# A change to a kernel

A Trainium2 kernel in Tile. Each change is traced through the code before it is run; then its result is given, and at the end why.

## The inputs

From the reference program:

~~~python
kernel_name = 'mk_cond_seq_d2_seqx_r2_c47fb6'
~~~

The reference program's inputs, by name, type and shape:

~~~text
x: float32 [32, 128, 512]
cond_1024: float32 [32, 512]
mask_BxS_bk0: bool [32, 128]
L0_cond_ada_w: float32 [512, 1536]
L0_cond_ada_b: float32 [1536]
L0_cond_ssm_w1: float32 [512, 512]
L0_cond_ssm_b1: float32 [512]
L0_cond_ssm_w2: float32 [512, 512]
L0_cond_ssm_b2: float32 [512]
L0_cond_bwd_w1: float32 [512, 512]
L0_cond_bwd_b1: float32 [512]
L0_cond_bwd_w2: float32 [512, 512]
L0_cond_bwd_b2: float32 [512]
L0_cond_ffada_w: float32 [512, 1536]
L0_cond_ffada_b: float32 [1536]
L0_cond_ff_w1: float32 [512, 1024]
L0_cond_ff_b1: float32 [1024]
L0_cond_ff_w2: float32 [1024, 512]
L0_cond_ff_b2: float32 [512]
L1_cond_ln1_w: float32 [512]
L1_cond_ln1_b: float32 [512]
L1_cond_ln2_w: float32 [512]
L1_cond_ln2_b: float32 [512]
L1_cond_wq: float32 [512, 512]
L1_cond_bq: float32 [512]
L1_cond_wk: float32 [512, 512]
L1_cond_bk: float32 [512]
L1_cond_wv: float32 [512, 512]
L1_cond_bv: float32 [512]
L1_cond_wo: float32 [512, 512]
L1_cond_bo: float32 [512]
L1_cond_wt_attn: float32 [512, 1024]
L1_cond_bt_attn: float32 [1024]
L1_cond_wt_ffn: float32 [512, 1024]
L1_cond_bt_ffn: float32 [1024]
L1_cond_w1: float32 [512, 2048]
L1_cond_b1: float32 [2048]
L1_cond_w2: float32 [2048, 512]
L1_cond_b2: float32 [512]
~~~

## The kernel

This version passes the check below. Parts that the changes do not touch are left out, as marked.

~~~python
import math
from contextlib import ExitStack
import concourse.bass as bass
import concourse.tile as tile
from concourse import mybir
from concourse.masks import make_identity
from concourse._compat import with_exitstack
F32 = mybir.dt.float32
FPR = mybir.dt.float32r
I32 = mybir.dt.int32
BF16 = mybir.dt.bfloat16
U8 = mybir.dt.uint8
U32 = mybir.dt.uint32
AF = mybir.ActivationFunctionType
ALU = mybir.AluOpType
AX = mybir.AxisListType
PSUM = bass.MemoryType.PSUM
DRAM = bass.MemoryType.DRAM
B, S, D = 32, 128, 512
NH, HD = 16, 32
EARLY = 6
LAG = 2
NOSLOT = 8192.0
@with_exitstack
def tile_kernel(ctx: ExitStack, tc: tile.TileContext, a: dict, out: bass.AP):
    nc = tc.nc
    P = 128
    cp = ctx.enter_context(tc.tile_pool(name="const", bufs=1))
    wp = ctx.enter_context(tc.tile_pool(name="w", bufs=40))
    rawp = ctx.enter_context(tc.tile_pool(name="raw", bufs=4))
    xp = ctx.enter_context(tc.tile_pool(name="x", bufs=8))
    sp = ctx.enter_context(tc.tile_pool(name="tmp", bufs=2))
    sm = ctx.enter_context(tc.tile_pool(name="small", bufs=3))
    dp = ctx.enter_context(tc.tile_pool(name="dram", bufs=1, space=DRAM))
    psy = ctx.enter_context(tc.tile_pool(name="psy", bufs=4, space=PSUM))
    psh = ctx.enter_context(tc.tile_pool(name="psh", bufs=2, space=PSUM))
    pst = ctx.enter_context(tc.tile_pool(name="pst", bufs=2, space=PSUM))
    uid = [0]
    mark = {}
    NOSYNC = mybir.DependencyInfo(mybir.DependencyClass.NoSync, mybir.DependencyReason.DATA)
    SYNC = mybir.DependencyInfo(mybir.DependencyClass.Sync, mybir.DependencyReason.DATA)
    def nm(s):
        uid[0] += 1
        return f"{s}_{uid[0]}"
    x_src = [a["x"][b] for b in range(B)]
    def load_x(src, b):
        t = xp.tile([P, D], F32, tag="x", name=nm("x"))
        nc.sync.dma_start(t, src[b])
        return t
    ident = cp.tile([P, P], F32, name="ident")
    make_identity(nc, ident)
    cond = sp.tile([P, D], F32, tag="xh", name="cond")
    nc.sync.dma_start(cond[:B, :], a["cond_1024"])
    abc = tc.alloc_tile_pool(name="abc", bufs=1, reuse_waits="tile")
    mrow = abc.tile([B, P // 4], I32, name="mrow")
    nc.scalar.dma_start(mrow, a["mask_BxS_bk0"])
    mrowf = abc.tile([B, P], F32, name="mrowf")
    nc.vector.tensor_copy(mrowf, mrow.bitcast(U8))
    ones = abc.tile([P, P], F32, name="ones")
    nc.vector.memset(ones, 1.0)
    upper = abc.tile([P, P], F32, name="upper")
    nc.gpsimd.affine_select(upper, ones, pattern=[[1, P]], compare_op=ALU.is_ge, fill=0.0, base=0,
                            channel_multiplier=-1)
    upper_s = abc.tile([B, B], F32, name="upper_s")
    nc.gpsimd.affine_select(upper_s, ones[:B, :B], pattern=[[1, B]], compare_op=ALU.is_ge, fill=0.0, base=-1,
                            channel_multiplier=-1)
    iota_i = sp.tile([P, 4, P], I32, tag="nf", name="iota_i", bufs=3)[:, 0, :]
    nc.gpsimd.iota(iota_i, pattern=[[1, P]], base=0, channel_multiplier=0)
    iota128 = abc.tile([P, P], F32, name="iota128")
    nc.vector.tensor_copy(iota128, iota_i)
    seg_i = abc.tile([P, 2, 4], I32, name="seg_i")
    nc.gpsimd.iota(seg_i, pattern=[[1, 2], [2, 4]], base=0, channel_multiplier=0)
    seg8 = abc.tile([P, 2, 4], F32, name="seg8")
    nc.vector.tensor_copy(seg8, seg_i)
    tok_i = abc.tile([P, 2, B], I32, name="tok_i")
    nc.gpsimd.iota(tok_i[:, 0, :], pattern=[[0, B]], base=0, channel_multiplier=1)
    nc.gpsimd.iota(tok_i[:, 1, :], pattern=[[1, B]], base=0, channel_multiplier=0)
    tok_sb = abc.tile([P, 2, B], BF16, name="tok_sb")
# ... lines 79 to 84 left out
    COL = {}
# ... lines 86 to 89 left out
    cols = cp.tile([P, nvec], F32, name="cols")
    def load_vecs():
        vrow = abc.tile([P, P], F32, name="vrow")
        for name, n in vec_rows:
            nc.sync.dma_start(vrow[COL[name] : COL[name] + n, :], a[name].rearrange("(n p) -> n p", p=P))
        pt = pst.tile([P, 4, P], F32, tag="t", name=nm("pt"))
        nc.tensor.transpose(pt[:, 0, :nvec], vrow[:nvec, :], ident[:nvec, :nvec])
        nc.vector.tensor_copy(cols, pt[:, 0, :nvec])
    last_row = [None]
    def row_bcast(pool, name, tag):
        t = pool.tile([P, D], F32, tag=tag, name=nm("row"), bufs=1)
        last_row[0] = nc.sync.dma_start(t, a[name].unsqueeze(0).to_broadcast([P, D]))
        return t
    mT = pst.tile([P, 4, P], F32, tag="t", name=nm("pt"))
    mTw = nc.tensor.transpose(mT[:, 0, :B], mrowf, ident[:B, :B])
    sil = sp.tile([P, D], F32, tag="xh", name="sil")
    nc.scalar.activation(sil[:B, :], cond[:B, :], AF.Silu)
    sT = cp.tile([P, 4, B], F32, name="sT")
    tT = cp.tile([P, 4, B], F32, name="tT")
    for src, dst in ((sil, sT), (cond, tT)):
        pt = pst.tile([P, 4, P], F32, tag="t", name=nm("pt"))
        for c in range(4):
            with tc.issue_after(mTw.ins):
                nc.tensor.transpose(pt[:, c, :B], src[:B, c * P : (c + 1) * P], ident[:B, :B])
        nc.vector.tensor_copy(dst, pt[:, :, :B])
    last_load = [None]
    def load_raw(src, kc, pool=None, tag="raw"):
        t = (pool or rawp).tile([P, D], F32, tag=tag, name=nm("raw"))
        last_load[0] = nc.sync.dma_start(t, src[kc * P : (kc + 1) * P, :])
        return t
    def ada_load(part, pool=None, tag="raw", wide=False):
        wn, _, _, cb = part
        src = a[wn][:, cb * D : (cb + 1) * D]
        if not wide:
            return [load_raw(src, kc, pool, tag) for kc in range(4)]
        t = pool.tile([P, 4, D], F32, tag=tag, name=nm("raw"))
        last_load[0] = nc.sync.dma_start(t, src.rearrange("(k p) n -> p k n", p=P))
        return [t[:, kc, :] for kc in range(4)]
    def ada_bias(parts):
        brow = sp.tile([P, D], F32, tag="xh", name=nm("brow"))
        for j, (wn, bn, lt, cb) in enumerate(parts):
            last_row[0] = nc.sync.dma_start(
                brow[32 * j : 32 * j + 32, :],
                a[bn][cb * D : (cb + 1) * D].unsqueeze(0).to_broadcast([32, D]),
            )
        return brow
    def ada_mm(parts, ws, steps=None, ps=None):
        if ps is None:
            ps = psy.tile([P, D], F32, tag="y", name=nm("ada"))
        for j, kc in steps or [(j, kc) for j in range(len(parts)) for kc in range(4)]:
            nc.tensor.matmul(
                ps[32 * j : 32 * j + 32, :], parts[j][2][:, kc, :], ws[j][kc],
                start=(kc == 0), stop=(kc == 3), tile_position=(0, 32 * j),
            )
        return ps
    def ada_emb(ps, brow, n, emb=None):
        if emb is None:
            emb = sp.tile([P, D], F32, tag="o", name=nm("emb"), bufs=3)
        nc.vector.tensor_tensor(emb[: 32 * n, :], ps[: 32 * n, :], brow[: 32 * n, :], ALU.add)
        return emb
    def ada_cols(emb, n):
        pt = pst.tile([P, 4, P], F32, tag="t", name=nm("pt"))
        for c in range(4):
            nc.tensor.transpose(
                pt[:, c, : 32 * n], emb[: 32 * n, c * P : (c + 1) * P], ident[: 32 * n, : 32 * n]
            )
        return pt
    def l0_cols(emb, key):
        pt = ada_cols(emb, 3)
        sc = cp.tile([P, 4, B], F32, name="sc" + key)
        sh = cp.tile([P, 4, B], F32, name="sh" + key)
        nc.vector.tensor_scalar_add(sc, pt[:, :, 0:32], 1.0)
        nc.vector.tensor_copy(sh, pt[:, :, 32:64])
        g = dp.tile([B, D], F32, name="gate" + key)
        nc.sync.dma_start(g, emb[64:96, :])
        return sc, sh, g
    L1_ADA = [
        ("L1_cond_wt_attn", "L1_cond_bt_attn", tT, 0), ("L1_cond_wt_attn", "L1_cond_bt_attn", tT, 1),
        ("L1_cond_wt_ffn", "L1_cond_bt_ffn", tT, 0), ("L1_cond_wt_ffn", "L1_cond_bt_ffn", tT, 1),
    ]
    def l1_cols(emb):
        pt = ada_cols(emb, 4)
        res = []
        for i, (wn, bn) in enumerate((("L1_cond_ln1_w", "L1_cond_ln1_b"), ("L1_cond_ln2_w", "L1_cond_ln2_b"))):
            sc1 = sm.tile([P, 4, B], F32, tag="sc1", name=nm("sc1"), bufs=2)
            nc.vector.tensor_scalar_add(sc1, pt[:, :, 64 * i + 32 : 64 * i + 64], 1.0)
            sc = cp.tile([P, 4, B], F32, name=f"scL{i}")
            sh = cp.tile([P, 4, B], F32, name=f"shL{i}")
            wcol = cols[:, COL[wn] : COL[wn] + 4].unsqueeze(2).to_broadcast([P, 4, B])
            bcol = cols[:, COL[bn] : COL[bn] + 4].unsqueeze(2).to_broadcast([P, 4, B])
            nc.vector.tensor_tensor(sc, sc1, wcol, ALU.mult)
            nc.vector.tensor_tensor(sc1, sc1, bcol, ALU.mult)
            nc.vector.tensor_tensor(sh, sc1, pt[:, :, 64 * i : 64 * i + 32], ALU.add)
            res.append((sc, sh))
        return res
    def prep(src, pool=None, tag="w", eng=None, after=None):
        pool = pool or wp
        res = []
        def gen():
            for kc in range(4):
                raw = load_raw(src, kc)
                if after is not None:
                    tc.add_manual_dep(last_load[0].ins, after.ins.name, SYNC, reason="after the gathers")
                hi = pool.tile([P, D], FPR, tag=tag, name=nm("whi"))
                lo = pool.tile([P, D], FPR, tag=tag, name=nm("wlo"))
                nc.scalar.copy(hi, raw)
                (eng or nc.vector).tensor_tensor(lo, raw, hi.bitcast(F32), ALU.subtract)
                res.append((hi, lo))
                yield
        return res, gen()
    def run(g):
        for _ in g:
            pass
    def stats_ops(xs, eps):
        n = len(xs)
        st = sm.tile([P, n, 6], F32, tag=f"st{n}", name=nm("st"))
        mv = sm.tile([P, n, 2], F32, tag=f"mv{n}", name=nm("mv"))
        v = sm.tile([P, n], F32, tag=f"v{n}", name=nm("v"))
        nmean = sm.tile([P, n], F32, tag=f"nm{n}", name=nm("nmean"))
        yi = sm.tile([P, n], I32, tag=f"yi{n}", name=nm("yi"))
        y = yi.bitcast(F32)
        w = sm.tile([P, n], F32, tag=f"nw{n}", name=nm("nw"))
        def ops():
            for i in range(n):
                yield nc.vector.bn_stats(st[:, i, :], xs[i])
                yield nc.vector.bn_aggr(mv[:, i, :], st[:, i, :])
            yield nc.vector.tensor_scalar_add(v, mv[:, :, 1], eps)
            yield nc.vector.tensor_scalar_mul(nmean, mv[:, :, 0], -1.0)
            yield nc.vector.tensor_scalar(yi, v.bitcast(I32), 1, None, ALU.logical_shift_right)
            yield nc.vector.tensor_scalar(yi, yi, -1, 0x5F3759DF, ALU.mult, ALU.add)
            for _ in range(3):
                yield nc.vector.tensor_tensor(w, y, y, ALU.mult)
                yield nc.vector.scalar_tensor_tensor(w, w, -0.5, v, ALU.mult, ALU.mult)
                yield nc.vector.scalar_tensor_tensor(y, w, 1.5, y, ALU.add, ALU.mult)
        return nmean, y, ops()
    def ln_stats(xs, eps):
        nmean, y, ops = stats_ops(xs, eps)
        run(ops)
        return nmean, y
    def in_order(*gens):
        prev = None
        for g, k in gens:
            for _ in range(k):
                i = next(g)
                if prev is not None:
                    tc.add_manual_dep(i.ins, prev.ins.name, NOSYNC, reason="an order that hides latencies")
                prev = i
    def ln(xs, b0, sc, sh, eps, nh, nl, eng=None):
        n = len(xs)
        nmean, y = ln_stats(xs, eps)
        yield
        for i in range(n):
            b = b0 + i
            xh = sp.tile([P, D], F32, tag="xh", name=nm("xh"))
            (eng or nc.gpsimd).tensor_scalar(xh, xs[i], nmean[:, i : i + 1], y[:, i : i + 1], ALU.add, ALU.mult)
            pt = pst.tile([P, 4, P], F32, tag="t", name=nm("pt"))
            for c in range(4):
                nc.tensor.transpose(pt[:, c, :], xh[:, c * P : (c + 1) * P], ident)
            nf = sp.tile([P, 4, P], F32, tag="nf", name=nm("nf"), bufs=3)
            for c in range(4):
                mark["nf"] = nc.scalar.activation(
                    nf[:, c, :], pt[:, c, :], AF.Identity, scale=sc[:, c, b : b + 1], bias=sh[:, c, b : b + 1]
                )
            tok = slice(i * P, (i + 1) * P)
            nc.vector.tensor_copy(nh[:, :, tok], nf)
            mark["nl"] = nc.vector.tensor_tensor(nl[:, :, tok], nf, nh[:, :, tok].bitcast(F32), ALU.subtract)
            yield
    def mlp_chunks(hp, TB, nh, nl, w1, gelu, bcol, parts=1):
        hs = {}
        def chunk(m, pool=psh, tag="h"):
            ph = pool.tile([P, TB], F32, tag=tag, name=nm("ph"))
            u, ms = w1(m // 4), slice((m % 4) * P, (m % 4) * P + P)
            np_ = 1 if m else parts
            for q in range(np_):
                tq = slice(q * TB // np_, (q + 1) * TB // np_)
                n = 0
                for kc in range(4):
                    whi, wlo = u[kc]
                    for l, rr in ((whi, nh), (whi, nl), (wlo, nh)):
                        nc.tensor.matmul(ph[:, tq], l[:, ms], rr[:, kc, tq], start=(n == 0), stop=(n == 11))
                        n += 1
            g = hp.tile([P, TB], F32, tag="g", name=nm("g"), bufs=2)
            mark["gelu"] = nc.scalar.activation(g, ph, gelu, bias=cols[:, bcol[m] : bcol[m] + 1])
            g2 = hp.tile([P, 2, TB], FPR, tag="g2", name=nm("g2"), bufs=4)
# ... lines 274 to 278 left out
    def mlp(TB, chunks, w2, nmc, hooks):
        nb = TB // P
        chunk, hs = chunks
        ys = [psy.tile([P, D], F32, tag="y", name=nm("y")) for _ in range(nb)]
# ... lines 283 to 301 left out
        return ys
    def store(dst, t):
        nc.sync.dma_start(dst, t)
    def colrange(name, n):
        return list(range(COL[name], COL[name] + n))
    abn = [
        tc.alloc_tile_pool(name="abn0", bufs=1, side="right", reuse_waits="tile"),
        tc.alloc_tile_pool(name="abn1", bufs=1, reuse_waits="tile"),
    ]
    abh = tc.alloc_tile_pool(name="abh", bufs=2, reuse_waits="tile")
    def new_n(pool, TB):
        return (
            pool.tile([P, 4, TB], FPR, tag="nh", name=nm("nh")),
            pool.tile([P, 4, TB], FPR, tag="nl", name=nm("nl")),
        )
    mcol = abc.tile([P, B], F32, name="mcol")
    nc.vector.tensor_copy(mcol, mT[:, 0, :B])
    rtot = sm.tile([B, 1], F32, tag="rtot", name="rtot", bufs=1)
    nc.vector.tensor_reduce(rtot, mrowf, AX.X, ALU.add)
    rtb = sp.tile([P, D], F32, tag="xh", name="rtb")[:B, :P]
    nc.vector.tensor_copy(rtb, rtot.to_broadcast([B, P]))
    pp = psh.tile([P, D], F32, tag="h", name=nm("pos"))
    nc.tensor.matmul(pp[:, :B], upper, mcol, start=True, stop=False)
    nc.tensor.matmul(pp[:, :B], rtb, upper_s, start=False, stop=True)
    pn = psh.tile([P, D], F32, tag="h", name=nm("cnt"))
    cntw = nc.tensor.matmul(pn[:, :1], rtb, ones[:B, :1], start=True, stop=True)
    cnt = abc.tile([P, 1], I32, name="cnt")
    nc.vector.tensor_copy(cnt, pn[:, :1])
    slot = abc.tile([P, B], F32, name="slot")
    nc.vector.scalar_tensor_tensor(slot, pp[:, :B], -1.0 - NOSLOT, mcol, ALU.add, ALU.mult)
    slot_i = abc.tile([P, B], I32, name="slot_i")
    nc.vector.tensor_scalar_add(slot_i, slot, NOSLOT)
    part_i = abc.tile([P, 2, B], I32, name="part_i")
    nc.vector.tensor_scalar(part_i[:, 0, :], slot_i, 63, None, ALU.bitwise_and)
    nc.vector.tensor_scalar(part_i[:, 1, :], slot_i, 6, None, ALU.logical_shift_right)
    part = abc.tile([P, 2, B], F32, name="part")
    nc.vector.tensor_copy(part, part_i)
    def token_list():
        rh = abc.tile([P, B, 2, 3, 4], BF16, tag="rh", name=nm("rh"), bufs=1)
        for h in range(2):
            rhw = nc.vector.tensor_tensor(
                rh[:, :, h, 2, :], part[:, 1, :].unsqueeze(2).to_broadcast([P, B, 4]),
                seg8[:, h, :].unsqueeze(1).to_broadcast([P, B, 4]), ALU.is_equal)
        for h in range(2):
            for k in range(2):
                nc.gpsimd.tensor_tensor(
                    rh[:, :, h, k, :], rh[:, :, h, 2, :], tok_sb[:, k, :].unsqueeze(2).to_broadcast([P, B, 4]), ALU.mult)
        pls = [psh.tile([P, D], F32, tag="h", name=nm("pl")) for _ in range(2)]
        for q in range(4):
            oh = sp.tile([P, 8, 64], BF16, tag=("nf", "o")[q // 3], name=nm("onehot"), bufs=3)
            with tc.issue_after(rhw.ins):
                nc.vector.tensor_tensor(
                    oh, iota128[:, :64].unsqueeze(1).to_broadcast([P, 8, 64]),
                    part[:, 0, 8 * q : 8 * q + 8].unsqueeze(2).to_broadcast([P, 8, 64]), ALU.is_equal)
            for k in range(8):
                b = 8 * q + k
                for h in range(2):
                    mark["pl"] = nc.tensor.matmul(
                        pls[h][64 * h : 64 * h + 64, :12], oh[:, k, :], rh[:, b, h, :, :],
                        start=(b == 0), stop=(b == B - 1), tile_position=(0, 64 * h))
        pl = sm.tile([P, 12], F32, tag="pl", name=nm("pl"), bufs=1)
        for h in range(2):
            nc.vector.tensor_copy(pl[64 * h : 64 * h + 64, :], pls[h][64 * h : 64 * h + 64, :12])
        idf = sm.tile([P, 4], F32, tag="idf", name=nm("idf"), bufs=2)
        nc.vector.scalar_tensor_tensor(idf, pl[:, 4:8], float(P), pl[:, 0:4], ALU.mult, ALU.add)
        ids = sm.tile([P, 4], I32, tag="ids", name=nm("ids"), bufs=2)
        nc.vector.tensor_copy(ids, idf)
        bidf = sm.tile([P, 4], F32, tag="bidf", name=nm("bidf"), bufs=2)
        nc.vector.tensor_copy(bidf, pl[:, 4:8])
        sf = sm.tile([P, 4], F32, tag="sf", name=nm("sf"), bufs=2)
        nc.vector.tensor_scalar(sf, pl[:, 8:12], -NOSLOT, NOSLOT, ALU.mult, ALU.add)
        nc.vector.tensor_tensor(sf, sf, idf, ALU.add)
        sids = sm.tile([P, 4], I32, tag="sids", name=nm("sids"), bufs=2)
        last = nc.vector.tensor_copy(sids, sf)
        bsel = sp.tile([P, D], F32, tag="xh", name=nm("bsel")).rearrange("p (i k) -> p i k", i=4)[:, :, :96]
        nc.vector.tensor_tensor(
            bsel.rearrange("p i (r b) -> p i r b", r=3),
            iota128[:, :B].unsqueeze(1).unsqueeze(1).to_broadcast([P, 4, 3, B]),
            bidf.unsqueeze(2).unsqueeze(2).to_broadcast([P, 4, 3, B]), ALU.is_equal)
        pt = pst.tile([P, 4, P], F32, tag="t", name=nm("pt"))
        for i in range(4):
            nc.tensor.transpose(pt[:96, i, :], bsel[:, i, :], ident)
        bT = abc.tile([96, 4, P], FPR, tag="bT", name=nm("bT"))
        bTw = nc.scalar.copy(bT, pt[:96])
        return ids.bitcast(U32), bT, sids.bitcast(U32), last, bTw
    L0_A, L0_FF = ([("L0_cond_" + w + "_w", "L0_cond_" + w + "_b", sT, j) for j in (1, 0, 2)] for w in ("ada", "ffada"))
    wsA = [ada_load(part, wp, "w") for part in L0_A]
    biasA = ada_bias(L0_A)
    with tc.issue_after(cntw.ins):
        psA = ada_mm(L0_A, wsA, [(0, 0), (0, 1)])
    embL = abc.tile([P, D], F32, name="embL")
    def after(load, ins):
        tc.add_manual_dep(load.ins, ins.ins.name, SYNC, reason="leave the DMA queues to the gathers")
    eh = abc.tile([96, D], FPR, name="eh")
    el = abc.tile([96, D], FPR, name="el")
    def gather(dst, src, idx, n):
        return nc.gpsimd.indirect_dma_start(
            out=dst, out_offset=None, in_=src, in_offset=bass.IndirectOffsetOnAxis(ap=idx, axis=0),
            bounds_check=n - 1, oob_is_err=False)
    x_flat = a["x"].rearrange("b s d -> (b s) d")
    x1 = dp.tile([B * S, D], F32, name="x1")
    def gather_x(ids):
        xs = []
        for i in range(4):
            t = xp.tile([P, D], F32, tag="x", name=nm("xg"))
            w = gather(t, x_flat, ids[:, i : i + 1], B * S)
            xs.append(t)
        return xs, w
    def emb_rows(dst, bT, i, k):
        r = slice(32 * k, 32 * k + 32)
        nc.tensor.matmul(dst, bT[r, i, :], eh[r, :], start=True, stop=False, tile_position=(32 * k, 0))
        nc.tensor.matmul(dst, bT[r, i, :], el[r, :], start=False, stop=True, tile_position=(32 * k, 0))
    def sel_norm(xs, bT, nh, nl):
        n = 4
        Es = [[], []]
        for k in range(2):
            for i in range(n):
                if k == 0:
                    E = psy.tile([P, D], F32, tag="y", name=nm("E"))
                elif i < 2:
                    E = pst.tile([P, 4, P], F32, tag="t", name=nm("E")).rearrange("p c t -> p (c t)")
                else:
                    E = psh.tile([P, D], F32, tag="h", name=nm("E"))
                emb_rows(E, bT, i, k)
                Es[k].append(E)
        (nmA, rsA, A), (nmB, rsB, Bg) = (stats_ops(xs[2 * h : 2 * h + 2], 1e-6) for h in range(2))
        nmean, rstd = ([(k[0], k[1])[i // 2][:, i % 2 : i % 2 + 1] for i in range(n)] for k in ((nmA, nmB), (rsA, rsB)))
        xhs = [sp.tile([P, D], F32, tag=("xh", "nf")[i // 2], name=nm("xh"), bufs=2 + i // 2) for i in range(n)]
        def normed():
            for i in range(n):
                yield nc.vector.scalar_tensor_tensor(xhs[i], xs[i], nmean[i], Es[0][i], ALU.add, ALU.mult)
                yield nc.vector.scalar_tensor_tensor(xhs[i], xhs[i], rstd[i], Es[1][i], ALU.mult, ALU.add)
        X = normed()
        in_order((A, 8), (Bg, 2), (A, 3), (Bg, 2), (A, 3), *((Bg, 1), (A, 1)) * 3, *((X, 1), (Bg, 2)) * 4, (Bg, 2), (X, 4))
        for i in range(n):
            xh = xhs[i]
            pt = pst.tile([P, 4, P], F32, tag="t", name=nm("pt"))
            for c in range(4):
                nc.tensor.transpose(pt[:, c, :], xh[:, c * P : (c + 1) * P], ident)
            tok = slice(i * P, (i + 1) * P)
            nc.scalar.copy(nh[:, :, tok], pt)
            last = nc.vector.tensor_tensor(nl[:, :, tok], pt, nh[:, :, tok].bitcast(F32), ALU.subtract)
        return last
    def sel_mlp(nh, nl, xs, bT, sids, hooks, opool, otag, obufs):
        Gs = []
        def gates():
            for i in range(4):
                G = abh.tile([P, D], F32, tag="G", name=nm("G"), bufs=4)
                pg = psh.tile([P, D], F32, tag="h", name=nm("pg"))
                emb_rows(pg, bT, i, 2)
                nc.scalar.copy(G, pg)
                Gs.append(G)
        def bias():
            for i in range(4):
                gr = opool.tile([P, D], F32, tag=otag, name=nm("gr"), bufs=obufs)
                nc.gpsimd.tensor_tensor(gr, Gs[i], rowA[0], ALU.mult)
                nc.gpsimd.tensor_tensor(xs[i], xs[i], gr, ALU.add)
        hooks.setdefault(1, []).append(gates)
        hooks.setdefault(4, []).append(bias)
        chunks = mlp_chunks(abh, 512, nh, nl, lambda u: wA[("ssm_w1", "bwd_w1")[u]], AF.Gelu,
                            colrange("L0_cond_ssm_b1", 4) + colrange("L0_cond_bwd_b1", 4))
        ys = mlp(512, chunks, lambda u: wA[("ssm_w2", "bwd_w2")[u]], 8, hooks)
        ws = []
        for i in range(4):
            nc.vector.tensor_tensor(ys[i], ys[i], Gs[i], ALU.mult)
            t = opool.tile([P, D], F32, tag=otag, name=nm("o"), bufs=obufs)
            nc.vector.tensor_tensor(t, ys[i], xs[i], ALU.add)
            w = nc.gpsimd.indirect_dma_start(
                out=x1[:, :], out_offset=bass.IndirectOffsetOnAxis(ap=sids[:, i : i + 1], axis=0), in_=t,
                in_offset=None, bounds_check=B * S - 1, oob_is_err=False)
            for w0 in ws:
                tc.declare_no_dep(w.ins, w0.ins, reason="the rows of different slots are different")
            ws.append(w)
        return ws
    ids0, bT0, sids0, sidw, bTw = token_list()
    with tc.issue_after(mark["pl"].ins):
        ada_mm(L0_A, wsA, [(0, 2), (0, 3)] + [(j, kc) for j in (1, 2) for kc in range(4)], psA)
    embA = ada_emb(psA, biasA, 3)
    nc.vector.tensor_scalar_add(embA[0:32, :], embA[0:32, :], 1.0)
    nc.scalar.copy(eh, embA[:96, :])
    nc.vector.tensor_tensor(el, embA[:96, :], eh.bitcast(F32), ALU.subtract)
    xs0, xg0 = gather_x(ids0)
    nA = new_n(abn[0], 512)
    def table(func, after):
        t = sm.tile([P, 4], F32, tag="warm", name=nm("warm"), bufs=1)
        with tc.issue_after(after.ins):
            return nc.scalar.activation(t, ident[:, :4], func)
    table(AF.Gelu, bTw)
    nl0 = sel_norm(xs0, bT0, *nA)
    wA = {}
    def prepA(k):
        wA[k], g = prep(a["L0_cond_" + k], eng=nc.gpsimd if k != "bwd_w1" else None,
                        after=xg0)
        with tc.issue_after(xg0.ins), tc.issue_after(nl0.ins):
            run(g)
    prepA("ssm_w1")
    prepA("ssm_w2")
    load_vecs()
    wsB = []
    for part_, tag in zip(L0_FF, ("nh", "nl")):
        with tc.issue_after(last_load[0].ins):
            wsB.append(ada_load(part_, abn[1], tag, wide=True))
            after(last_load[0], xg0)
    with tc.issue_after(last_load[0].ins):
        wsB.append(ada_load(L0_FF[2], xp, "x"))
        biasB = ada_bias(L0_FF)
    adas = {"B": l0_cols(ada_emb(ada_mm(L0_FF, wsB), biasB, 3), "B")}
    def copy_x(m):
        with tc.issue_after((last_row if m == 0 else last_load)[0].ins):
            for k in (range(4) if m == 0 else range(3 * m + 1, 3 * m + 4)):
                nc.sync.dma_start(x1[k * 256 : (k + 1) * 256, :], x_flat[k * 256 : (k + 1) * 256, :])
    x2 = [dp.tile([P, D], F32, name=f"x2_{b}") for b in range(B)]
    x3 = [dp.tile([P, D], F32, name=f"x3_{b}") for b in range(B)]
    def unitsB():
        return [a["L0_cond_ff_w1"][:, 0:512], a["L0_cond_ff_w2"][0:512, :],
                a["L0_cond_ff_w1"][:, 512:1024], a["L0_cond_ff_w2"][512:1024, :]]
    def unitsC():
        return [a["L1_cond_" + k] for k in ("wq", "wk", "wv", "wo")]
    def unitsD():
        r = []
        for u in range(4):
            r.append(a["L1_cond_w1"][:, u * 512 : (u + 1) * 512])
            r.append(a["L1_cond_w2"][u * 512 : (u + 1) * 512, :])
        return r
    wB, wC, wD = [], [], []
    uB, uC, uD = unitsB(), unitsC(), unitsD()
    def prep_into(lst, src, pool=None, tag="w", eng=None):
        def f():
            res, g = prep(src, pool, tag, eng)
            lst.append(res)
            run(g)
        return f
    def rows():
        r = row_bcast(abh, "L0_cond_ssm_b2", "rowA")
        after(last_row[0], xg0)
        r2 = row_bcast(abh, "L0_cond_bwd_b2", "rowB")
        after(last_row[0], xg0)
        with tc.issue_after(nl0.ins):
            nc.vector.tensor_tensor(r, r, r2, ALU.add)
        rowA.append(r)
    rowA = []
    hooks = {m: [lambda m=m: copy_x(m)] for m in range(1, 5)}
    copy_x(0)
    def after_gelu(f):
        def g():
            with tc.issue_after(mark["gelu"].ins):
                f()
        return g
    hooks[0] = [after_gelu(lambda: prepA("bwd_w1"))]
    hooks[1] += [after_gelu(lambda: prepA("bwd_w2")), rows]
    hooks[3].append(prep_into(wB, uB[0]))
    wsL, biasL = [], []
    def loadL():
        with tc.issue_after(last_load[0].ins):
            wsL.append(ada_load(L1_ADA[0], abn[1], "nh", wide=True))
            wsL.append(ada_load(L1_ADA[1], abn[1], "nl", wide=True))
            wsL.append(ada_load(L1_ADA[2], xp, "x"))
            wsL.append(ada_load(L1_ADA[3]))
            biasL.append(ada_bias(L1_ADA))
    hooks[4].append(loadL)
    scat = sel_mlp(*nA, xs0, bT0, sids0, hooks, sp, "o", 3)
    with tc.issue_after(mark["mm"].ins):
        ada_emb(ada_mm(L1_ADA, wsL), biasL[0], 4, embL)
    n_sel = nc.values_load(cnt[0:1, 0:1], min_val=0, max_val=B * S,
                           skip_runtime_bounds_check_because="a count of 4096 mask entries")
    with tc.For_i(512, n_sel, 512) :
        nc.vector.tensor_scalar_add(seg8, seg8, 8.0)
        idsL, bTL, sidsL, _, _ = token_list()
        xsL, _ = gather_x(idsL)
        nL = new_n(abn[0], 512)
        sel_norm(xsL, bTL, *nL)
        for w in sel_mlp(*nL, xsL, bTL, sidsL, {}, abh, "g", 2):
            for w0 in scat:
                tc.declare_no_dep(w.ins, w0.ins, reason="the rows of different slots are different")
    x_last = [None]
    def load_x1(b):
        t = xp.tile([P, D], F32, tag="x", name=nm("x"))
        x_last[0] = ld = nc.sync.dma_start(t, x1[b * P : (b + 1) * P, :])
        for w in scat:
            tc.add_manual_dep(ld.ins, w.ins.name, SYNC, reason="the rows of the selected tokens")
        return t
    xc, nC = {}, {}
    def ln2(src, i, cp_, pool, sc, sh, store_n, store_x):
        if cp_ == 0:
            store_n[i] = new_n(pool, 256)
            store_x[i] = []
        b = 2 * i + cp_
        x_t = load_x(src, b)
        store_x[i].append(x_t)
        nh, nl = store_n[i]
        tok = slice(cp_ * P, cp_ * P + P)
        run(ln([x_t], b, sc, sh, 1e-5, nh[:, :, tok], nl[:, :, tok]))
    x_cur = [load_x1(i) for i in range(4)]
    n_cur = new_n(abn[0], 512)
    for b0, b1 in ((0, 1), (1, 4)):
        run(ln(x_cur[b0:b1], b0, adas["B"][0], adas["B"][1], 1e-6, *(n[:, :, b0 * P : b1 * P] for n in n_cur), eng=nc.vector))
    ln0_last = mark["nl"]
    with tc.issue_after(x_last[0].ins):
        prep_into(wB, uB[1], eng=nc.gpsimd)()
    table(AF.Gelu_apprx_tanh, mark["nf"])
    rowB = row_bcast(abh, "L0_cond_ff_b2", "rowB")
    with tc.issue_after(last_load[0].ins):
        x_next = [load_x1(4 + i) for i in range(4)]
    for i in range(8):
        hooks = {}
        def add(m, f):
            hooks.setdefault(m, []).append(f)
        if i == 0:
            for u in (2, 3):
                add(u - 2, after_gelu(prep_into(wB, uB[u], eng=nc.gpsimd)))
        if i == 1:
            add(1, lambda: adas.__setitem__("L1", l1_cols(embL)))
        if i == 3:
            add(2, prep_into(wC, uC[0]))
        if i == 7:
            abn[0].release()
            cn = tc.alloc_tile_pool(name="cn", bufs=2, side="right", reuse_waits="tile")
            for k in range(4):
                add(4 + k, lambda k=k: ln2(x2, k // 2, k % 2, cn, *adas["L1"][0], nC, xc))
            add(4, prep_into(wC, uC[1]))
            add(4 + LAG, prep_into(wC, uC[2]))
            add(8, prep_into(wC, uC[3]))
        if i < 7:
            nn, xs = new_n(abn[(i + 1) % 2], 512), x_next
            g = ln(xs, (i + 1) * 4, adas["B"][0], adas["B"][1], 1e-6, *nn)
            def step(g=g):
                with tc.issue_after(ln0_last.ins):
                    next(g, None)
            for m in (1, 4, 5, 6, 7):
                add(m, step)
        Gs = []
        for bi in range(4):
            G = abh.tile([P, D], F32, tag="G", name=nm("G"), bufs=4)
            with tc.issue_after(x_last[0].ins):
                nc.sync.dma_start(G, adas["B"][2][i * 4 + bi : i * 4 + bi + 1, :].to_broadcast([P, D]))
            Gs.append(G)
        chunks = mlp_chunks(abh, 512, *n_cur, lambda u: wB[2 * u], AF.Gelu_apprx_tanh, colrange("L0_cond_ff_b1", 8),
                            1 if i else 2)
        ys = mlp(512, chunks, lambda u: wB[2 * u + 1], 8, hooks)
        for bi in range(4):
            t = sp.tile([P, D], F32, tag="o", name=nm("o"), bufs=3)
            nc.vector.tensor_tensor(t, ys[bi], rowB, ALU.add)
            nc.vector.tensor_tensor(t, t, Gs[bi], ALU.mult)
            nc.gpsimd.tensor_tensor(t, t, x_cur[bi], ALU.add)
            store(x2[i * 4 + bi], t)
        if i < 7:
            n_cur, x_cur = nn, xs
            if i < 6:
                x_next = [load_x1((i + 2) * 4 + k) for k in range(4)]
# ... lines 651 to 654 left out
    cqk = tc.alloc_tile_pool(name="cqk", bufs=2, reuse_waits="tile")
    cpool = tc.alloc_tile_pool(name="cpool", bufs=2, side="right", reuse_waits="tile")
# ... lines 657 to 660 left out
    SCALE = 1.0 / math.sqrt(HD)
    NB2 = B // 2
    q_, k_, v_, o_ = {}, {}, {}, {}
    def qk_half(i, h):
        if h == 0:
            q_[i] = cqk.tile([P, 4, 256], F32, tag="q", name=nm("q"))
            k_[i] = cqk.tile([P, 4, 256], F32, tag="k", name=nm("k"))
            v_[i] = []
        nh, nl = nC[i]
        for wu, bn, dst in ((wC[0], "L1_cond_bq", q_[i]), (wC[1], "L1_cond_bk", k_[i])):
            ph = psh.tile([P, 2, 256], F32, tag="h", name=nm("ph"))
# ... lines 672 to 685 left out
    def v_half(i, h):
        nh, nl = nC[i]
        ph = psh.tile([P, D], F32, tag="h", name=nm("ph"))
        tok = slice(h * P, h * P + P)
        n = 0
        for kc in range(4):
# ... lines 692 to 695 left out
        v = cpool.tile([P, D], F32, tag="v", name=nm("v"), bufs=5)
        nc.vector.tensor_tensor(v, ph, bvr, ALU.add)
        v_[i].append(v)
    def scores(i, h):
        Ss = [psy.tile([P, 4, P], F32, tag="y", name=nm("S")) for _ in range(4)]
# ... lines 701 to 709 left out
        p = cpool.tile([P, 4, 4, P], F32, tag="p", name=nm("p"), bufs=2)
        mx = sm.tile([P, 4, 4], F32, tag="mx", name=nm("mx"))
        ss = sm.tile([P, 4, 4], F32, tag="ss", name=nm("ss"))
# ... lines 713 to 722 left out
    def av(i, h, p):
        if h == 0:
            o_[i] = (cpool.tile([P, 4, 256], FPR, tag="oh", name=nm("oh"), bufs=1),
                     cpool.tile([P, 4, 256], FPR, tag="ol", name=nm("ol"), bufs=1))
        oh, ol = o_[i]
        pa = psh.tile([P, 4, P], F32, tag="h", name=nm("pa"))
        for cc in range(2):
            for b in range(2):
                cb = cc * 2 + b
                pt = pst.tile([P, 4, P], F32, tag="t", name=nm("pt"))
                for j in range(4):
                    nc.tensor.transpose(pt[:, j, :], p[:, j, cb, :], ident)
                pT = sp.tile([P, 4, P], F32, tag="nf", name=nm("pT"), bufs=3)
# ... lines 736 to 748 left out
    def oproj(i):
        oh, ol = o_.pop(i)
        for b in range(2):
            tok = slice(b * P, b * P + P)
            ph = psh.tile([P, D], F32, tag="h", name=nm("ph"))
# ... lines 754 to 759 left out
            t = sp.tile([P, D], F32, tag="o", name=nm("o"), bufs=3)
# ... lines 761 to 795 left out
    dn = tc.alloc_tile_pool(name="dpool", bufs=2, reuse_waits="tile")
    def chunksD(i):
        return mlp_chunks(dn, 256, *nD[i], lambda u: wD[2 * u], AF.Gelu, colrange("L1_cond_b1", 16))
# ... lines 799 to 808 left out
    for u in range(5, 8):
        pool = tc.alloc_tile_pool(name=f"wx{u}", bufs=8, reuse_waits="tile")
        wx.append(pool)
        prep_into(wD, uD[u], pool, "w")()
    for i in range(NB2):
        hooks = {}
# ... lines 815 to 818 left out
        for bi in range(2):
            t = sp.tile([P, D], F32, tag="o", name=nm("o"), bufs=3)
# ... lines 821 to 827 left out
_INS = [
# ... lines 829 to 837 left out
def kernel(**inputs):
# ... lines 839 to 843 left out
    for name in _INS:
# ... lines 845 to 848 left out
        args[name] = nc.dram_tensor(
            f"in_{name}_dram", v.shape, mybir.dt.from_np(v.dtype), kind="ExternalInput"
        ).ap()
    out = nc.dram_tensor("out_0_dram", (B, S, D), F32, kind="ExternalOutput").ap()
# ... lines 853 to 857 left out
~~~

## The check

Each version is built for the chip and then run in the instruction-level simulator with its race detector on. The run must end, and the outputs must be finite and agree with the reference within bounds. A version can fail by a data race, a semaphore race, a deadlock, NaN or inf, wrong values, a read of memory that it has not written, or a refusal by the build. The simulator fills memory that was never written with NaN and refuses most reads of bytes that still belong to an earlier tile. Tile gives a tile its slot at its first write; tiles of one tag take their slots in the order in which the code first writes them, while other ready work may be reordered; a deadlock over slots is found when the kernel is built.

## Change 1, to the kernel above

~~~diff
--- before.py
+++ after.py
@@ -20,6 +20,7 @@
 NH, HD = 16, 32
 EARLY = 6
 LAG = 2
+LOADL = 5
 NOSLOT = 8192.0
 @with_exitstack
 def tile_kernel(ctx: ExitStack, tc: tile.TileContext, a: dict, out: bass.AP):
@@ -135,8 +136,8 @@
         return brow
     def ada_mm(parts, ws, steps=None, ps=None):
         if ps is None:
-            ps = psy.tile([P, D], F32, tag="y", name=nm("ada"))
-        for j, kc in steps or [(j, kc) for j in range(len(parts)) for kc in range(4)]:
+            ps = psh.tile([P, D], F32, tag="h", name=nm("ada"))
+        for j, kc in steps or [(j, kc) for kc in range(4) for j in range(len(parts))]:
             nc.tensor.matmul(
                 ps[32 * j : 32 * j + 32, :], parts[j][2][:, kc, :], ws[j][kc],
                 start=(kc == 0), stop=(kc == 3), tile_position=(0, 32 * j),
@@ -226,8 +227,7 @@
         nmean, y, ops = stats_ops(xs, eps)
         run(ops)
         return nmean, y
-    def in_order(*gens):
-        prev = None
+    def in_order(*gens, prev=None):
         for g, k in gens:
             for _ in range(k):
                 i = next(g)
@@ -346,7 +346,7 @@
             for k in range(2):
                 nc.gpsimd.tensor_tensor(
                     rh[:, :, h, k, :], rh[:, :, h, 2, :], tok_sb[:, k, :].unsqueeze(2).to_broadcast([P, B, 4]), ALU.mult)
-        pls = [psh.tile([P, D], F32, tag="h", name=nm("pl")) for _ in range(2)]
+        pl = psh.tile([P, D], F32, tag="h", name=nm("pl"))
         for q in range(4):
             oh = sp.tile([P, 8, 64], BF16, tag=("nf", "o")[q // 3], name=nm("onehot"), bufs=3)
             with tc.issue_after(rhw.ins):
@@ -357,13 +357,11 @@
                 b = 8 * q + k
                 for h in range(2):
                     mark["pl"] = nc.tensor.matmul(
-                        pls[h][64 * h : 64 * h + 64, :12], oh[:, k, :], rh[:, b, h, :, :],
+                        pl[64 * h : 64 * h + 64, :12], oh[:, k, :], rh[:, b, h, :, :],
                         start=(b == 0), stop=(b == B - 1), tile_position=(0, 64 * h))
-        pl = sm.tile([P, 12], F32, tag="pl", name=nm("pl"), bufs=1)
-        for h in range(2):
-            nc.vector.tensor_copy(pl[64 * h : 64 * h + 64, :], pls[h][64 * h : 64 * h + 64, :12])
         idf = sm.tile([P, 4], F32, tag="idf", name=nm("idf"), bufs=2)
-        nc.vector.scalar_tensor_tensor(idf, pl[:, 4:8], float(P), pl[:, 0:4], ALU.mult, ALU.add)
+        nc.vector.tensor_scalar_mul(idf, pl[:, 4:8], float(P))
+        nc.vector.tensor_tensor(idf, pl[:, 0:4], idf, ALU.add)
         ids = sm.tile([P, 4], I32, tag="ids", name=nm("ids"), bufs=2)
         nc.vector.tensor_copy(ids, idf)
         bidf = sm.tile([P, 4], F32, tag="bidf", name=nm("bidf"), bufs=2)
@@ -373,27 +371,32 @@
         nc.vector.tensor_tensor(sf, sf, idf, ALU.add)
         sids = sm.tile([P, 4], I32, tag="sids", name=nm("sids"), bufs=2)
         last = nc.vector.tensor_copy(sids, sf)
-        bsel = sp.tile([P, D], F32, tag="xh", name=nm("bsel")).rearrange("p (i k) -> p i k", i=4)[:, :, :96]
+        bsel = sp.tile([P, D], F32, tag="xh", name=nm("bsel")).rearrange("p (i k) -> p i k", i=4)
         nc.vector.tensor_tensor(
-            bsel.rearrange("p i (r b) -> p i r b", r=3),
-            iota128[:, :B].unsqueeze(1).unsqueeze(1).to_broadcast([P, 4, 3, B]),
-            bidf.unsqueeze(2).unsqueeze(2).to_broadcast([P, 4, 3, B]), ALU.is_equal)
+            bsel.rearrange("p i (r b) -> p i r b", r=4),
+            iota128[:, :B].unsqueeze(1).unsqueeze(1).to_broadcast([P, 4, 4, B]),
+            bidf.unsqueeze(2).unsqueeze(2).to_broadcast([P, 4, 4, B]), ALU.is_equal)
         pt = pst.tile([P, 4, P], F32, tag="t", name=nm("pt"))
         for i in range(4):
-            nc.tensor.transpose(pt[:96, i, :], bsel[:, i, :], ident)
-        bT = abc.tile([96, 4, P], FPR, tag="bT", name=nm("bT"))
-        bTw = nc.scalar.copy(bT, pt[:96])
+            nc.tensor.transpose(pt[:, i, :], bsel[:, i, :], ident)
+        bT = abc.tile([P, 4, P], FPR, tag="bT", name=nm("bT"))
+        bTw = nc.scalar.copy(bT, pt)
         return ids.bitcast(U32), bT, sids.bitcast(U32), last, bTw
     L0_A, L0_FF = ([("L0_cond_" + w + "_w", "L0_cond_" + w + "_b", sT, j) for j in (1, 0, 2)] for w in ("ada", "ffada"))
-    wsA = [ada_load(part, wp, "w") for part in L0_A]
+    wsA = [[], [], []]
+    for kc in range(4):
+        for ws, (wn, _, _, cb) in zip(wsA, L0_A):
+            ws.append(load_raw(a[wn][:, cb * D : (cb + 1) * D], kc, wp, "w"))
+    L0_A, wsA = ([v[j] for j in (0, 0, 1, 2)] for v in (L0_A, wsA))
     biasA = ada_bias(L0_A)
+    stepsA = [(j, kc) for kc in range(4) for j in range(4)]
     with tc.issue_after(cntw.ins):
-        psA = ada_mm(L0_A, wsA, [(0, 0), (0, 1)])
+        psA = ada_mm(L0_A, wsA, stepsA[:4], psy.tile([P, D], F32, tag="y", name=nm("ada")))
     embL = abc.tile([P, D], F32, name="embL")
     def after(load, ins):
         tc.add_manual_dep(load.ins, ins.ins.name, SYNC, reason="leave the DMA queues to the gathers")
-    eh = abc.tile([96, D], FPR, name="eh")
-    el = abc.tile([96, D], FPR, name="el")
+    eh = abc.tile([P, D], FPR, name="eh")
+    el = abc.tile([P, D], FPR, name="el")
     def gather(dst, src, idx, n):
         return nc.gpsimd.indirect_dma_start(
             out=dst, out_offset=None, in_=src, in_offset=bass.IndirectOffsetOnAxis(ap=idx, axis=0),
@@ -408,14 +411,16 @@
             xs.append(t)
         return xs, w
     def emb_rows(dst, bT, i, k):
-        r = slice(32 * k, 32 * k + 32)
-        nc.tensor.matmul(dst, bT[r, i, :], eh[r, :], start=True, stop=False, tile_position=(32 * k, 0))
-        nc.tensor.matmul(dst, bT[r, i, :], el[r, :], start=False, stop=True, tile_position=(32 * k, 0))
-    def sel_norm(xs, bT, nh, nl):
+        if k == 0:
+            return nc.tensor.matmul(dst, bT[:64, i, :], eh[:64, :], start=True, stop=True, tile_position=(0, 0))
+        r = slice(32 * k + 32, 32 * k + 64)
+        nc.tensor.matmul(dst, bT[r, i, :], eh[r, :], start=True, stop=False, tile_position=(r.start, 0))
+        nc.tensor.matmul(dst, bT[r, i, :], el[r, :], start=False, stop=True, tile_position=(r.start, 0))
+    def sel_norm(xs, bT, nh, nl, prev=None):
         n = 4
         Es = [[], []]
-        for k in range(2):
-            for i in range(n):
+        for i in range(n):
+            for k in range(2):
                 if k == 0:
                     E = psy.tile([P, D], F32, tag="y", name=nm("E"))
                 elif i < 2:
@@ -432,7 +437,8 @@
                 yield nc.vector.scalar_tensor_tensor(xhs[i], xs[i], nmean[i], Es[0][i], ALU.add, ALU.mult)
                 yield nc.vector.scalar_tensor_tensor(xhs[i], xhs[i], rstd[i], Es[1][i], ALU.mult, ALU.add)
         X = normed()
-        in_order((A, 8), (Bg, 2), (A, 3), (Bg, 2), (A, 3), *((Bg, 1), (A, 1)) * 3, *((X, 1), (Bg, 2)) * 4, (Bg, 2), (X, 4))
+        in_order((A, 8), (Bg, 2), (A, 3), (Bg, 2), (A, 3), *((Bg, 1), (A, 1)) * 3, *((X, 1), (Bg, 2)) * 4, (Bg, 2), (X, 4),
+                 prev=prev)
         for i in range(n):
             xh = xhs[i]
             pt = pst.tile([P, 4, P], F32, tag="t", name=nm("pt"))
@@ -475,11 +481,12 @@
         return ws
     ids0, bT0, sids0, sidw, bTw = token_list()
     with tc.issue_after(mark["pl"].ins):
-        ada_mm(L0_A, wsA, [(0, 2), (0, 3)] + [(j, kc) for j in (1, 2) for kc in range(4)], psA)
-    embA = ada_emb(psA, biasA, 3)
-    nc.vector.tensor_scalar_add(embA[0:32, :], embA[0:32, :], 1.0)
-    nc.scalar.copy(eh, embA[:96, :])
-    nc.vector.tensor_tensor(el, embA[:96, :], eh.bitcast(F32), ALU.subtract)
+        ada_mm(L0_A, wsA, stepsA[4:], psA)
+    embA = ada_emb(psA, biasA, 4)
+    nc.vector.tensor_scalar_add(embA[:64, :], embA[:64, :], 1.0)
+    nc.scalar.copy(eh, embA)
+    nc.vector.tensor_tensor(eh[32:64, :], embA[32:64, :], eh[32:64, :].bitcast(F32), ALU.subtract)
+    elw = nc.vector.tensor_tensor(el[64:, :], embA[64:, :], eh[64:, :].bitcast(F32), ALU.subtract)
     xs0, xg0 = gather_x(ids0)
     nA = new_n(abn[0], 512)
     def table(func, after):
@@ -487,7 +494,7 @@
         with tc.issue_after(after.ins):
             return nc.scalar.activation(t, ident[:, :4], func)
     table(AF.Gelu, bTw)
-    nl0 = sel_norm(xs0, bT0, *nA)
+    nl0 = sel_norm(xs0, bT0, *nA, elw)
     wA = {}
     def prepA(k):
         wA[k], g = prep(a["L0_cond_" + k], eng=nc.gpsimd if k != "bwd_w1" else None,
@@ -497,17 +504,15 @@
     prepA("ssm_w1")
     prepA("ssm_w2")
     load_vecs()
-    wsB = []
-    for part_, tag in zip(L0_FF, ("nh", "nl")):
+    wsB, biasB, adas = [], [], {}
+    def loadB():
         with tc.issue_after(last_load[0].ins):
-            wsB.append(ada_load(part_, abn[1], tag, wide=True))
-            after(last_load[0], xg0)
-    with tc.issue_after(last_load[0].ins):
-        wsB.append(ada_load(L0_FF[2], xp, "x"))
-        biasB = ada_bias(L0_FF)
-    adas = {"B": l0_cols(ada_emb(ada_mm(L0_FF, wsB), biasB, 3), "B")}
+            wsB.append(ada_load(L0_FF[0], abn[1], "nh", wide=True))
+            wsB.append(ada_load(L0_FF[1], abn[1], "nl", wide=True))
+            wsB.append(ada_load(L0_FF[2], xp, "x"))
+            biasB.append(ada_bias(L0_FF))
     def copy_x(m):
-        with tc.issue_after((last_row if m == 0 else last_load)[0].ins):
+        with tc.issue_after(last_load[0].ins):
             for k in (range(4) if m == 0 else range(3 * m + 1, 3 * m + 4)):
                 nc.sync.dma_start(x1[k * 256 : (k + 1) * 256, :], x_flat[k * 256 : (k + 1) * 256, :])
     x2 = [dp.tile([P, D], F32, name=f"x2_{b}") for b in range(B)]
@@ -553,15 +558,14 @@
     wsL, biasL = [], []
     def loadL():
         with tc.issue_after(last_load[0].ins):
-            wsL.append(ada_load(L1_ADA[0], abn[1], "nh", wide=True))
-            wsL.append(ada_load(L1_ADA[1], abn[1], "nl", wide=True))
-            wsL.append(ada_load(L1_ADA[2], xp, "x"))
-            wsL.append(ada_load(L1_ADA[3]))
+            for part_ in L1_ADA:
+                wsL.append(ada_load(part_))
             biasL.append(ada_bias(L1_ADA))
-    hooks[4].append(loadL)
+    hooks[2].append(loadB)
     scat = sel_mlp(*nA, xs0, bT0, sids0, hooks, sp, "o", 3)
     with tc.issue_after(mark["mm"].ins):
-        ada_emb(ada_mm(L1_ADA, wsL), biasL[0], 4, embL)
+        embB = ada_emb(ada_mm(L0_FF, wsB), biasB[0], 3)
+    adas["B"] = l0_cols(embB, "B")
     n_sel = nc.values_load(cnt[0:1, 0:1], min_val=0, max_val=B * S,
                            skip_runtime_bounds_check_because="a count of 4096 mask entries")
     with tc.For_i(512, n_sel, 512) :
@@ -610,7 +614,11 @@
             for u in (2, 3):
                 add(u - 2, after_gelu(prep_into(wB, uB[u], eng=nc.gpsimd)))
         if i == 1:
-            add(1, lambda: adas.__setitem__("L1", l1_cols(embL)))
+            def l1_ada():
+                loadL()
+                ada_emb(ada_mm(L1_ADA, wsL, [(j, kc) for j in range(4) for kc in range(4)]), biasL[0], 4, embL)
+                adas["L1"] = l1_cols(embL)
+            add(1, l1_ada)
         if i == 3:
             add(2, prep_into(wC, uC[0]))
         if i == 7:
~~~

### Trace

1. The hunks, in order.
 - `LOADL = 5`: a name with no printed use.
 - `ada_mm`: default PSUM tile moves from psy "y" to psh "h"; default steps become kc outer, j inner.
 - `in_order` gets `prev`.
 - `token_list`: one psh tile `pl` replaces two plus an SBUF copy; idf is made by two instructions; bsel, pt and bT grow from 96 to 128 columns/partitions.
 - `wsA`: loaded kc outer; L0_A and wsA become four entries (0,0,1,2); psA is an explicit psy tile.
 - eh, el: 128 partitions.
 - `emb_rows`: k=0 is one matmul over 64 rows; k=1,2 use rows 64 and 96.
 - `sel_norm`: E tiles are made i outer; `prev=elw`.
 - embA: four groups, a low part in eh[32:64].
 - wsB moves to `loadB` in hooks[2]; its matmuls follow the first `sel_mlp`.
 - `copy_x(0)` is ordered after last_load.
 - The L1 loads move to i == 1, hook 1, all with tag "raw".

2. Column groups in `pl`. Do two interleaved accumulations in one bank clear each other? For h=0 the output is partitions 0-63, for h=1 it is 64-127, with `tile_position=(0, 64 * h)`. Start is set at b=0 for both, then b=1..30 add, and b=31 stops. The Trainium skill's PSUM page gives the zero region as bank × written quadrants: quadrants 0,1 against 2,3. They are disjoint, and both use the same row tile, so different column tiles may share the bank. Columns 0:12 of all 128 partitions are written before any read.

3. Vector reads of `pl`. The removed copy had made idf's two tensor inputs SBUF. Now `tensor_scalar_mul(idf, pl[:, 4:8], float(P))` has one PSUM input and `tensor_tensor(idf, pl[:, 0:4], idf, ...)` has one PSUM and one SBUF. Each stays within the limit of one PSUM tensor input. bidf and sf read one slice each. The value is batch*128 + token, as before.

4. The four-entry rebinding. `([v[j] for j in (0, 0, 1, 2)] for v in (L0_A, wsA))` evaluates its tuple before assignment, so both old lists are used. wsA[0] holds the scale columns for kc 0..3, since each pass appends one per part. The groups become: rows 0-31 scale, 32-63 scale again, 64-95 shift, 96-127 gate. `biasA` follows the rebinding and writes four blocks of 32 rows. stepsA[:4] is kc=0 for j=0..3 (start); stepsA[4:] is kc=1,2,3 (stop on 3). All 16 steps occur once.

5. Is eh/el fully written where read? `ada_emb(psA, biasA, 4)` writes 128 rows; +1 covers rows 0-63. eh gets the rounded value everywhere; then eh[32:64] = embA[32:64] − eh[32:64], both inputs starting in quadrant 1, in place at identical addresses. Rows 0-31 and 32-63 of embA are computed from the same weights and bias, so this is the low part of the scale. el[0:64] is never written, but `emb_rows` reads el only for r = 64:96 (k=1) and 96:128 (k=2). k=0 reads bT[:64] and eh[:64]; with bsel repeated four times, both halves pick the same batch: hi + lo. The values stand.

6. Legality of the row tiles. K=64 at (0,0) and K=32 at (64,0) and (96,0) start where their operands start; the TensorE page lists 0/32/64/96 as row positions. eh and el are written as FPR by scalar and vector instructions. The k=0 and k=1 outputs are different E tiles, hence different banks.

7. PSUM slots in `sel_norm`. psy order: psA, then four E. The fourth E needs psA's slot; psA is freed by `embA`, which does not need any E. pst: bT's pt, then E for i=0,1; psh: pn and pl precede E for i=2,3, and pl's readers are all earlier vector work. The later pt transposes wait for Es[1][0], freed by the second X pass, which `in_order` places before them. `elw` as prev sits before all stats in vector order and depends on psA and bias only. There is no cycle.

8. `loadB` in hook 2. Slots: abn[1] "nh" and "nl" are unused so far; "x" has 8, xs0 holds 4, so four loads fit. biasB takes "xh", whose earlier tiles are freed by the transposes. The removed `after(..., xg0)` edges ordered these loads after the gathers; the destinations differ, so no memory order goes with them. hooks[2] has run by the end of `sel_mlp` if `mlp` calls it; its body is partly left out, but hooks 1, 3 and 4 are used the same way. `ada_mm(L0_FF, wsB)` then interleaves three quadrants of one psh bank, with starts at kc=0, disjoint as in step 2. `adas["B"]` is set before `ln` first reads it, and x1 copies still cover 4+3+3+3+3 = 16 blocks.

9. `loadL` with "raw". Sixteen loads pass through four slots, all written in the code before any matmul. Can this lock? The loads run j outer, kc inner: load 4 is (1,0), needing the slot of (0,0). `ada_mm` is given `[(j, kc) for j in range(4) for kc in range(4)]`, so matmul (0,0) comes first and needs only load 0. Middle: load 8, (2,0), needs matmul (1,0), which needs load 4. Last: load 15 needs matmul 11. Each wait points backward. With the new default order, matmul (1,0) is second and (2,0) third, where (2,0) needs load 8 and (3,0) would need load 12; but (0,1) would come after. Load 6 needs (0,1), while load 8, behind 6, is needed by (2,0) before (0,1): that order would lock. The explicit steps avoid it.

10. Other resources of `l1_ada`. Its PSUM tile is psh "h": at hook 1 all four psy slots belong to `ys`, so the tag change matters. Earlier "h" tiles are freed by gelu, independent of raw. The bias loads follow the 16 raw loads in the code; brow needs an "xh" slot whose earlier users belong to i=0's ln. G loads of i=1 and x_next loads for i=2 precede in the code. abc's embL is written and read here; abc lies below abn1 and abh, both in use at this point. `adas["L1"]` is set at i=1 and first read at i=7.

11. `For_i`. eh, el, bT, seg8 keep their names; tokens of later rounds use prev=None. Tiles of wsB are consumed before the loop, and no L1 load now spans it. SBUF use shrinks by the removed `pl` copy; partition growth costs no bytes per partition.

12. Weighing: no fault found. The riskiest access is the 16 raw tiles over 4 slots in hook 1, closed by the explicit j-outer steps passed to `ada_mm`; next is the row tile at 96, closed by the allowed start positions. The forecast is that the version will pass, with some doubt left for the omitted `mlp` lines.

Verdict before the run: it passes the check (chance of passing: 84 in 100).

### Result

The version passed the check.

## Why change 1 passed

A near version deadlocked:

~~~text
DeadlockException: Deadlock detected!
Tile raw_177_907 (needed by I-908, InstDMACopy from kernel.py::119) is waiting for a slot of tag 'w' of pool 'w' (bufs=40); all of that tag's slots are held by whi_103_604, whi_106_610, whi_109_616, whi_112_622, whi_118_649, whi_121_655, whi_124_661, whi_127_667, whi_153_780, whi_156_786, whi_159_792, whi_162_798, whi_71_452, whi_74_458, whi_77_464, whi_80_470, whi_83_476, whi_86_482, whi_89_488, whi_92_494, wlo_104_605, wlo_107_611, wlo_110_617, wlo_113_623, wlo_119_650, wlo_122_656, wlo_125_662, wlo_128_668, wlo_154_781, wlo_157_787, wlo_160_793, wlo_163_799, wlo_72_453, wlo_75_459, wlo_78_4 [cut]
[cut]
~~~

From that version to this one:

~~~diff
--- before.py
+++ after.py
@@ -21,5 +21,5 @@
 EARLY = 6
 LAG = 2
-LOADL = 6
+LOADL = 5
 NOSLOT = 8192.0
 @with_exitstack
@@ -560,14 +560,11 @@
         with tc.issue_after(last_load[0].ins):
             for part_ in L1_ADA:
-                wsL.append(ada_load(part_, wp, "w"))
+                wsL.append(ada_load(part_))
             biasL.append(ada_bias(L1_ADA))
     hooks[2].append(loadB)
-    hooks.setdefault(LOADL, []).append(loadL)
     scat = sel_mlp(*nA, xs0, bT0, sids0, hooks, sp, "o", 3)
     with tc.issue_after(mark["mm"].ins):
         embB = ada_emb(ada_mm(L0_FF, wsB), biasB[0], 3)
-        psL = ada_mm(L1_ADA, wsL)
     adas["B"] = l0_cols(embB, "B")
-    ada_emb(psL, biasL[0], 4, embL)
     n_sel = nc.values_load(cnt[0:1, 0:1], min_val=0, max_val=B * S,
                            skip_runtime_bounds_check_because="a count of 4096 mask entries")
@@ -618,5 +615,9 @@
                 add(u - 2, after_gelu(prep_into(wB, uB[u], eng=nc.gpsimd)))
         if i == 1:
-            add(1, lambda: adas.__setitem__("L1", l1_cols(embL)))
+            def l1_ada():
+                loadL()
+                ada_emb(ada_mm(L1_ADA, wsL, [(j, kc) for j in range(4) for kc in range(4)]), biasL[0], 4, embL)
+                adas["L1"] = l1_cols(embL)
+            add(1, l1_ada)
         if i == 3:
             add(2, prep_into(wC, uC[0]))
~~~

The change moves the L1 adaLN loads, and their place and their pool are the easiest things to get wrong. The near version ran `loadL` from `hooks.setdefault(LOADL, [])`, inside `sel_mlp`, with `ada_load(part_, wp, "w")`. That asks for 16 tiles of tag "w".

The message's visible list names 20 `whi` tiles and `wlo` tiles from the same groups, with its end cut. Five prepped units of eight tiles make 40, the whole of `bufs=40`: by code order likely ssm_w1, ssm_w2, bwd_w1, bwd_w2 and `uB[0]`. The `For_i` body reads the four `wA` units again, and `wB[0]` serves the later loop. Both uses come after `ada_mm(L1_ADA, wsL)` in the code, and their psh tiles of tag "h" are first written after its tile, whose first matmul needs raw_177_907, so no slot frees for raw_177_907.

The passing version calls `loadL` at `i == 1`, after the loop, with `ada_load(part_)`, so the tiles use tag "raw" with four slots. Earlier raw tiles free once `prep` has split them. The explicit steps `for j in range(4) for kc in range(4)` consume the tiles in load order: load n needs only matmul n-4.

The deciding rule is that a tile can take a used slot of its tag only after the last reader of the tile that holds it, so that reader must not come after work that waits for the new tile. It comes from the checker's stated slot rule and the message.

On a chip. No chip run of this version is shown, and a pass in the simulator leaves that open.

The trace in hindsight. The forecast was right. Step 9 decided it: 16 loads over four raw slots, load 8 waiting for matmul (1,0) and load 15 for matmul 11, which recounts correctly. Step 11 noted only that no L1 load "now spans" the loop; it did not count tag "w", where four `wA` units hold 32 slots and `wB[0]` eight. Step 9's claim that the kc-outer order "would lock" is not run. Step 10's claim that all four psy slots belong to `ys` at hook 1 is not shown: a slot is given at the first write, and the lines of `mlp` that write `ys` are left out. Step 8 rested on left-out `mlp` lines for when hook 2 runs; the result settles that doubt, and the slot doubts of steps 7 and 10, for the build and the simulator only.

To carry over. When staged loads move to another hook or pool, count the tag's slots held by tiles that later code, a runtime loop included, still reads. When loads outnumber slots, check that the consumers take them in load order.
